# A change to a kernel

A Trainium2 kernel in raw Bass. Each change is traced through the code before it is run; then its result is given, and at the end why.

## The inputs

From the reference program:

~~~python
kernel_name = 'mk_gnn_preln_d2_gnn_r8_5cfd81'
~~~

The reference program's inputs, by name, type and shape:

~~~text
x: float32 [6250, 128]
src: int32 [206250]
dst: int32 [206250]
edge_attr_128: float32 [206250, 128]
edge_weight: float32 [206250]
L0_gnn_kernel: float32 [128, 128]
L0_gnn_bias: float32 [128]
L1_gnn_W_fwd: float32 [256, 128]
L1_gnn_b_fwd: float32 [128]
L1_gnn_W_back: float32 [256, 128]
L1_gnn_b_back: float32 [128]
L1_gnn_gamma: float32 [128]
L1_gnn_beta: float32 [128]
~~~

## The kernel

This version passes the check below. Parts that the changes do not touch are left out, as marked.

~~~python
from contextlib import ExitStack
import numpy as np
import concourse.bass as bass
from concourse import mybir
F32 = mybir.dt.float32
BF16 = mybir.dt.bfloat16
I16 = mybir.dt.int16
I32 = mybir.dt.int32
ALU = mybir.AluOpType
ACT = mybir.ActivationFunctionType
AX_X = mybir.AxisListType.X
N = 6250
E = 206250
F = 128
P = 128
NP, NT = 125, 50
J = 8
GE = P * J
NG = 2 * -(-E // (2 * GE))
EP = NG * GE
FULL = E // GE
EC = EP // P
ROWFULL, ROWTAIL = divmod(E, EC)
TAILP, TAILJ = divmod(E - FULL * GE, J)
PADKEY = N
SPARE = N + 1
ROWS = 6400
REC = 4
K = 4
LN_EPS = 1e-5
AGG_EPS = 1e-7
SLOPE = 0.01
WJ = 2 * J
SLOTS = 64
STEP = 4
NEAR = 16 * -(-(E // STEP + 1) // 16)
TILES = ROWS // P
HI = -(-N // P)
SUPER = TILES // 2
PAIRS = P
HH = 2 * HI
ROUND = 12582912.0
NODE_CUTS = (slice(0, 120), slice(120, NP))
EDGE_CUTS = (slice(0, 112), slice(112, ROWFULL))
def semaphores(nc, ctx, prefix):
    taken = []
    def sem(name):
        taken.append(nc.alloc_semaphore(prefix + name))
        return taken[-1]
    def clear():
        nc.clear_and_free_semaphores(taken)
        nc.all_engine_barrier()
    ctx.callback(clear)
    return sem
class Net:
    pass
def setup_and_degrees(nc, d):
    with ExitStack() as ctx:
        sb = lambda name, shape, dt=F32: ctx.enter_context(nc.sbuf_tensor(name, shape, dt))
        sem = semaphores(nc, ctx, "setup_")
        CUT = 10
# ... lines 62 to 67 left out
        rec = sb("rec", [P, NG, REC, J])
# ... lines 69 to 106 left out
        step = sem("step")
        stored = sem("stored")
        cleared = sem("cleared")
        AT, THEN = 20, 36
        SECTIONS = ((1, AT, "offsets"), (AT, THEN, "deviations"), (THEN, NG // 4, None))
        block = ctx.enter_context(nc.Block())
        @block.sync
        def _(sp):
# ... lines 115 to 139 left out
            sp.dma_start(groups(d.dst_offset), rel16[:]).then_inc(stored, 16)
            sp.dma_start(d.rec.rearrange("g p r -> p g r"), rec[:].rearrange("p g r j -> p g (r j)")).then_inc(stored, 16)
            sp.wait_ge(g_ready, 1)
            for cut in NODE_CUTS:
# ... lines 144 to 147 left out
        def _(pool):
            nc.gpsimd.memset(d.ident[:], 0.0).then_inc(ident_ready, 1)
            nc.gpsimd.memset(d.ones[:], 1.0).then_inc(iota_ready, 1)
            nc.gpsimd.iota(iota_i[:], pattern=[[1, P]], base=0, channel_multiplier=0).then_inc(iota_ready, 1)
            nc.gpsimd.iota(d.part_i[:], pattern=[[0, J]], base=0, channel_multiplier=1).then_inc(iota_ready, 1)
            pool.wait_ge(ident_ready, 1)
            nc.gpsimd.affine_select(out=d.ident[:], in_=d.ident[:], compare_op=ALU.not_equal, fill=1.0, base=0,
# ... lines 155 to 161 left out
        def _(act):
            act.wait_ge(x_in, 32)
            for t in range(NT):
                if t >= 2:
                    act.wait_ge(sums_ready, t - 1)
                nc.scalar.activation(scratch[:, t % 2, :], x[:, t, :], ACT.Copy, accum_out=stat[:, 0, t:t + 1]).then_inc(sums_ready, 1)
            act.wait_ge(mean_ready, 1)
            for t in range(NT):
                act.wait_ge(sums_ready, NT + t - 1)
                nc.scalar.activation(scratch[:, t % 2, :], x[:, t, :], ACT.Square, bias=stat[:, 0, t:t + 1], accum_out=stat[:, 1, t:t + 1]).then_inc(sums_ready, 1)
            act.wait_ge(var_ready, 1)
            nc.scalar.activation(stat[:, 2, :], stat[:, 1, :], ACT.Sqrt).then_inc(std_ready, 1)
# ... lines 174 to 179 left out
        def _(dve):
            count = [0]
            def link(ins):
                count[0] += 1
                ins.then_inc(done, 1)
                dve.wait_ge(done, count[0])
# ... lines 186 to 213 left out
            nc.vector.tensor_copy(w_parts[:, 2, :, :], twice(row_f[:]))
            nc.vector.tensor_copy(numbers[:], d.iota[:]).then_inc(parts_ready, 1)
            dve.wait_ge(parts_ready, 1)
            def offsets():
                dve.wait_ge(base_ready, 1)
                link(nc.vector.tensor_copy(base_b[:], spread[:, 0:NG]))
                nc.vector.tensor_copy(d.base_i[:], base_b[0:1, :])
                nc.vector.tensor_tensor(rel_f, dst_f, base_b[:].unsqueeze(2).to_broadcast([P, NG, J]), ALU.subtract).then_inc(rec_ready, 1)
                dve.wait_ge(rec_ready, 1)
                nc.vector.tensor_copy(rel16[:], rel_f).then_inc(rec_ready, 1)
# ... lines 224 to 228 left out
                dve.wait_ge(sums_ready, NT)
                nc.vector.tensor_scalar(stat[:, 0, :], stat[:, 0, :], -1.0 / F, None, ALU.mult).then_inc(mean_ready, 1)
            def deviations():
                dve.wait_ge(wide_summed, 1)
                nc.vector.tensor_scalar(d.windowed[:], spread[0:1, 256:257], 0.5, None, ALU.is_lt)
                dve.wait_ge(sums_ready, 2 * NT)
                nc.vector.tensor_scalar(stat[:, 1, :], stat[:, 1, :], 1.0 / F, LN_EPS, ALU.mult, ALU.add).then_inc(var_ready, 1)
                dve.wait_ge(std_ready, 1)
                link(nc.vector.reciprocal(stat[:, 1, :], stat[:, 2, :]))
                nc.vector.tensor_tensor(stat[:, 0, :], stat[:, 0, :], stat[:, 1, :], ALU.mult).then_inc(scale_ready, 1)
            def one_hots(i, h):
                n = 2 * i + h
                pair = lambda t, width: t[:, bass.ds(WJ * n, WJ), :].unsqueeze(2).to_broadcast([P, WJ, width // 2, 2])
                counted = lambda width: numbers[:, 0:width].rearrange("p (c two) -> p c two", two=2).unsqueeze(1).to_broadcast([P, WJ, width // 2, 2])
                for m, cols in enumerate((col_w[:, h, :, 3, :], col_hot[:, h, :, :])):
                    nc.vector.tensor_tensor(in_twos(cols), counted(NT), pair(col_of[:, m, :, :], NT), ALU.is_equal).then_inc(step, 1)
                    nc.vector.tensor_tensor(in_twos(row_hot[:, h, m, :, :]), counted(P), pair(row_of[:, m, :, :], P), ALU.is_equal)
                dve.wait_ge(step, 2 * n + 1)
                for part in range(3):
                    last = nc.vector.tensor_tensor(in_twos(col_w[:, h, :, part, :]), in_twos(col_w[:, h, :, 3, :]), pair(w_parts[:, part, :, :], NT), ALU.mult)
                last.then_inc(hot_ready, 1)
# ... lines 250 to 268 left out
            link(nc.vector.tensor_scalar(has_edge[:], deg[:], 0.0, None, ALU.is_gt))
            nc.vector.tensor_scalar(deg[:], deg[:], 1e-30, None, ALU.max).then_inc(var_ready, 1)
            dve.wait_ge(std_ready, 2)
            link(nc.vector.reciprocal(stat[:, 0, :], stat[:, 2, :]))
            link(nc.vector.tensor_tensor(d.dinv[:], stat[:, 0, :], has_edge[:], ALU.mult))
            dve.wait_ge(normed, NT)
            nc.vector.tensor_tensor(x[:], x[:], d.dinv[:].unsqueeze(2).to_broadcast([NP, NT, F]), ALU.mult).then_inc(g_ready, 1)
        @block.tensor
        def _(pe):
            def offsets():
                pe.wait_ge(rec_in, 16 * 3)
                pe.wait_ge(iota_ready, 3)
                nc.tensor.matmul(spread[:, 0:NG], d.ones[0:1, :], dst_f[0:1, :, 0], start=True, stop=True).then_inc(base_ready, 1)
                pe.wait_ge(wide_ready, 1)
                nc.tensor.matmul(spread[0:1, 256:257], wide[:, 2:3], d.ones[:, 0:1], start=True, stop=True).then_inc(wide_summed, 1)
            def chunks(i, h, first, last):
                pe.wait_ge(hot_ready, 2 * i + h + 1)
                for j in range(WJ):
                    ends = dict(start=first and j == 0, stop=last and j == WJ - 1)
                    nc.tensor.matmul(hist[:, 0:4 * NT], row_hot[:, h, 0, j, :], col_w[:, h, j, :, :].rearrange("p s n -> p (s n)"), **ends)
                    done_with = nc.tensor.matmul(hist_dst[:, 0:NT], row_hot[:, h, 1, j, :], col_hot[:, h, j, :], **ends)
                done_with.then_inc(hist_ready if last else hot_used, 1)
            chunks(0, 0, True, False)
            chunks(0, 1, False, False)
            for begin, end, then in SECTIONS:
                with pe.Fori(begin, end) as i:
                    chunks(i, 0, False, False)
                    chunks(i, 1, False, False)
                if then == "offsets":
                    offsets()
            chunks(NG // 4, 0, False, True)
def edge_pass(nc, d, name, rows_from, row_at, key_row, tables, weighted=False, attr=False, window_sums=False):
    width = tables[0].shape[1]
    windowed = row_at is None
    key_lin = (d.src_key, d.dst_key)[key_row]
    with ExitStack() as ctx:
        sb = lambda nm, shape, dt=F32: ctx.enter_context(nc.sbuf_tensor(f"{name}_{nm}", shape, dt))
        sem = semaphores(nc, ctx, name + "_")
        rec = sb("rec", [P, 2, REC, J])
        key_b = sb("key_b", [P, 2, P, J], I16)
        same = sb("same", [P, 2, J, P])
        earlier = sb("earlier", [P, J, P])
        before = sb("before", [P, J])
        to_f = sb("to_f", [P, J])
        to_i = sb("to_i", [P, 2, J], I32)
        pay = sb("pay", [P, 2, J, F])
        sums = sb("sums", [P, 2, J, width])
        if not windowed:
            at_i = sb("at_i", [P, 2, J], I32)
            rows = sb("rows", [P, 2, J, F])
        if attr:
            attrs = sb("attrs", [P, 2, J, F])
        if windowed:
            rel_b = sb("rel_b", [P, 2, P, J], BF16)
            window = sb("window", [P, 2, F])
            spread_hot = sb("spread_hot", [P, 2, J, P])
            sum_hot = sb("sum_hot", [P, 2, J, P])
        B = 4
        PAIR = J // 2
        bank, row_bank, win_bank = d.bank[0:B], d.bank[4:6], d.bank[6:8]
        rec_in = [sem(f"rec_in{h}") for h in range(2)]
        key_in = [sem(f"key_in{h}") for h in range(2)]
        at_in = [sem(f"at_in{h}") for h in range(2)]
        attr_in = [sem(f"attr_in{h}") for h in range(2)]
        tail_in = sem("tail_in")
        rel_in = [sem(f"rel_in{h}") for h in range(2)]
        window_in = [sem(f"window_in{h}") for h in range(2)]
        rows_in = [[sem(f"rows_in{h}_{j}") for j in range(J)] for h in range(2)] if not windowed else None
        spread_ready, same_ready, sum_ready = sem("spread_ready"), sem("same_ready"), sem("sum_ready")
        step, to_ready = sem("step"), sem("to_ready")
        row_ready = sem("row_ready")
        paid = sem("paid")
        summed = sem("summed")
        group_done = sem("group_done")
        window_added = sem("window_added")
        staged = sem("staged")
        turns, load_turns = sem("turns"), sem("load_turns")
        added = [sem(f"added{k}") for k in range(K)]
        per_table = J // K
        LAST = NG // 2 - 1
        block = ctx.enter_context(nc.Block())
        def loop(eng, half):
            half(0, 0, True)
            half(0, 1, True)
            with eng.Fori(1, LAST) as i:
                half(i, 0, False)
                half(i, 1, False)
            half(LAST, 0, False)
            half(LAST, 1, False)
        def group_at(g):
            return slice(g * GE, (g + 1) * GE) if isinstance(g, int) else bass.ds(g * GE, GE)
        @block.sync
        def _(sp):
            def half(i, h, first):
                g = 2 * i + h
                if not first:
                    sp.wait_ge(to_ready, g - 1)
                    sp.sem_inc(load_turns, 1)
                    sp.wait_ge(paid, J * (g - 1))
                    sp.sem_inc(load_turns, 1)
                everywhere = lambda a: a[group_at(g)].rearrange("(o e) -> o e", o=1).to_broadcast([P, GE])
                flat = lambda t: t[:, h, :, :].rearrange("p q j -> p (q j)")
                sp.dma_start(rec[:, h, :, :].rearrange("p r j -> p (r j)"),
                             d.rec[bass.ds(g, 1), :, :].rearrange("o p r -> (o p) r")).then_inc(rec_in[h], 16)
                if windowed:
                    sp.dma_start(flat(rel_b), everywhere(d.dst_offset)).then_inc(rel_in[h], 16)
                sp.dma_start(flat(key_b), everywhere(key_lin)).then_inc(key_in[h], 16)
                if not first:
                    sp.wait_ge(group_done, g - 1)
                    sp.sem_inc(load_turns, 1)
                if windowed:
                    base = sp.value_load(d.base_i[0:1, bass.ds(g, 1)], min_val=0, max_val=N)
                    sp.dma_start(window[:, h, :], rows_from[bass.ds(base, P), :]).then_inc(window_in[h], 16)
                if not windowed:
                    sp.dma_start(at_i[:, h, :], row_at[group_at(g)].rearrange("(p j) -> p j", j=J)).then_inc(at_in[h], 16)
                if attr and not (isinstance(g, int) and g == FULL):
                    sp.dma_start(flat(attrs), d.edge_attr[group_at(g), :].rearrange("(p j) f -> p (j f)", j=J)).then_inc(attr_in[h], 16)
                if attr and isinstance(g, int) and g == FULL:
                    at = g * GE + TAILP * J
                    sp.dma_start(flat(attrs[0:TAILP]), d.edge_attr[g * GE:at, :].rearrange("(p j) f -> p (j f)", j=J)).then_inc(attr_in[h], 16)
                    sp.dma_start(attrs[TAILP:TAILP + 1, h, 0:TAILJ, :].rearrange("p j f -> p (j f)"),
                                 d.edge_attr[at:E, :].rearrange("(p j) f -> p (j f)", p=1)).then_inc(tail_in, 16)
            loop(sp, half)
        @block.gpsimd
        def _(pool):
# ... lines 394 to 402 left out
                    pool.sem_inc(turns, 1)
                nc.gpsimd.indirect_dma_start(
                    out=rows[:, h, j, :], out_offset=None, in_=rows_from,
                    in_offset=bass.IndirectOffsetOnAxis(ap=at_i[:, h, j:j + 1], axis=0)).then_inc(rows_in[h][j], 16)
            def scatter(i, h, j, first):
                g = 2 * i + h
                if j == 0:
                    pool.wait_ge(to_ready, g + 1)
                if j % 2 == 0:
                    pool.wait_ge(staged, PAIR * g + j // 2 + 1)
                    for k in (j % K, j % K + 1):
                        if not (first and h == 0 and j < K):
                            pool.wait_ge(added[k], 16 * (per_table * g + j // K))
                    pool.sem_inc(turns, 1)
                nc.gpsimd.indirect_dma_start(
                    out=tables[j % K], out_offset=bass.IndirectOffsetOnAxis(ap=to_i[:, h, j:j + 1], axis=0),
                    in_=sums[:, h, j, :], in_offset=None, compute_op=ALU.add).then_inc(added[j % K], 16)
            for j in range(J):
                gather(0, 0, j, True)
            for j in range(J):
                gather(0, 1, j, True)
                scatter(0, 0, j, True)
            with pool.Fori(1, NG // 2) as i:
                for j in range(J):
                    gather(i, 0, j, False)
                    scatter(i - 1, 1, j, False)
                for j in range(J):
                    gather(i, 1, j, False)
                    scatter(i, 0, j, False)
            for j in range(J):
                scatter(LAST, 1, j, False)
            for k in range(K):
                pool.wait_ge(added[k], 16 * per_table * NG)
        @block.vector
        def _(dve):
            def add_window(g, h):
                dve.wait_ge(group_done, g + 1)
                base = dve.value_load(d.base_i[0:1, bass.ds(g, 1)], min_val=0, max_val=N)
                if not isinstance(g, int) or g > 0:
                    dve.wait_ge(window_added, g)
                at = bass.ds(base, P)
                nc.vector.tensor_tensor(d.attr_sums[:, at], d.attr_sums[:, at], win_bank[h][:, 0:P], ALU.add).then_inc(window_added, 1)
            def half(i, h, first):
                g = 2 * i + h
                dve.wait_ge(rec_in[h], 16 * (i + 1))
                if not first:
                    dve.wait_ge(group_done, g - 1)
                per_edge = lambda r: rec[:, h, r, :].unsqueeze(2).to_broadcast([P, J, P])
                by_chunk = lambda t: t[:, h, :, :].rearrange("p q j -> p j q")
                if windowed:
                    dve.wait_ge(rel_in[h], 16 * (i + 1))
                    nc.vector.tensor_tensor(spread_hot[:, h, :, :], by_chunk(rel_b), d.part[:, 0:1].unsqueeze(2).to_broadcast([P, J, P]), ALU.is_equal).then_inc(spread_ready, 1)
                dve.wait_ge(key_in[h], 16 * (i + 1))
                nc.vector.tensor_tensor(same[:, h, :, :], by_chunk(key_b), per_edge(key_row), ALU.is_equal).then_inc(same_ready, 1)
                if windowed:
                    nc.vector.tensor_tensor(sum_hot[:, h, :, :], d.iota[:].unsqueeze(1).to_broadcast([P, J, P]), per_edge(2),
                                            ALU.is_equal).then_inc(sum_ready, 1)
                dve.wait_ge(same_ready, g + 1)
                nc.vector.tensor_tensor(earlier[:], same[:, h, :, :], d.before_me[:].unsqueeze(1).to_broadcast([P, J, P]), ALU.mult).then_inc(step, 1)
                nc.vector.tensor_tensor(to_f[:], d.spare[:], rec[:, h, key_row, :], ALU.subtract)
                dve.wait_ge(step, 4 * g + 1)
                nc.vector.reduce_sum(before[:], earlier[:], AX_X).then_inc(step, 1)
                dve.wait_ge(step, 4 * g + 2)
                nc.vector.scalar_tensor_tensor(to_f[:], before[:], 0.0, to_f[:], ALU.is_gt, ALU.mult).then_inc(step, 1)
                dve.wait_ge(step, 4 * g + 3)
                nc.vector.tensor_tensor(to_f[:], to_f[:], rec[:, h, key_row, :], ALU.add).then_inc(step, 1)
                dve.wait_ge(step, 4 * g + 4)
                if not first:
                    for k in range(K):
                        dve.wait_ge(added[k], 16 * per_table * (g - 1))
                nc.vector.tensor_copy(to_i[:, h, :], to_f[:]).then_inc(to_ready, 1)
                dve.wait_ge(to_ready, g + 1)
                if windowed and not (first and h == 0):
                    add_window(g - 1, 1 - h)
            loop(dve, half)
            if windowed:
                add_window(NG - 1, 1)
        @block.tensor
        def _(pe):
            def half(i, h, first):
                g = 2 * i + h
                def spread(j):
                    if not windowed or j >= J:
                        return
                    if not (first and h == 0 and j < 2):
                        pe.wait_ge(paid, J * g + j - 1)
                    nc.tensor.matmul(row_bank[j % 2][:, 0:F], spread_hot[:, h, j, :], window[:, h, :], start=True, stop=True).then_inc(row_ready, 1)
                if windowed:
                    pe.wait_ge(spread_ready, g + 1)
                    pe.wait_ge(window_in[h], 16 * (i + 1))
                spread(0)
                spread(1)
                pe.wait_ge(same_ready, g + 1)
                if windowed:
                    pe.wait_ge(sum_ready, g + 1)
                    if not first:
                        pe.wait_ge(window_added, g - 1)
                if attr:
                    pe.wait_ge(attr_in[h], 16 * (i + 1))
                    if isinstance(i, int) and g == FULL:
                        pe.wait_ge(tail_in, 16)
                for j in range(J):
                    ends = dict(start=(j == 0), stop=(j == J - 1))
                    if window_sums:
                        nc.tensor.matmul(win_bank[h][:, 0:P], attrs[:, h, j, :], sum_hot[:, h, j, :], **ends)
                    pe.wait_ge(paid, J * g + j + 1)
                    if j % 2 == 0 and not (first and h == 0):
                        pe.wait_ge(staged, PAIR * (g - 1) + j // 2 + 1)
                    at = j % 2 * width
                    last = nc.tensor.matmul(bank[j // 2][:, at:at + F], same[:, h, j, :], pay[:, h, j, :], start=True, stop=True)
                    if attr:
                        last = nc.tensor.matmul(bank[j // 2][:, at + F:at + 2 * F], same[:, h, j, :], attrs[:, h, j, :], start=True, stop=True)
                    last.then_inc(summed, 1)
                    spread(j + 2)
                pe.wait_ge(summed, J * (g + 1))
                pe.sem_inc(group_done, 1)
            loop(pe, half)
        @block.scalar
        def _(act):
            def half(i, h, first):
                g = 2 * i + h
                def make_pay(j):
                    if j >= J:
                        return
                    if j == 0:
                        act.wait_ge(rec_in[h], 16 * (i + 1))
                        if not first:
                            act.wait_ge(group_done, g - 1)
                    if windowed:
                        act.wait_ge(row_ready, J * g + j + 1)
                        row = row_bank[j % 2][:, 0:F]
                    else:
                        act.wait_ge(rows_in[h][j], 16 * (i + 1))
                        row = rows[:, h, j, :]
                    if weighted:
                        nc.scalar.activation(pay[:, h, j, :], row, ACT.Copy, scale=rec[:, h, 3, j:j + 1]).then_inc(paid, 1)
                    else:
                        nc.scalar.copy(pay[:, h, j, :], row).then_inc(paid, 1)
                make_pay(0)
                for j in range(J):
                    make_pay(j + 1)
                    if j % 2 == 0:
                        continue
                    act.wait_ge(summed, J * g + j + 1)
                    if not first:
                        for k in (j % K - 1, j % K):
                            act.wait_ge(added[k], 16 * (per_table * (g - 2) + j // K + 1))
                    nc.scalar.copy(sums[:, h, j - 1:j + 1, :].rearrange("p j f -> p (j f)"), bank[j // 2][:, 0:2 * width]).then_inc(staged, 1)
            loop(act, half)
def gcn_nodes(nc, d):
    with ExitStack() as ctx:
        sb = lambda name, shape, dt=F32: ctx.enter_context(nc.sbuf_tensor("n1_" + name, shape, dt))
        sem = semaphores(nc, ctx, "n1_")
        HT = NT // 2
        PB = 3
        acc = sb("acc", [NP, NT, F])
        part = sb("part", [NP, PB, HT, F])
        x = sb("x", [NP, NT, F])
        scaled = sb("scaled", [NP, 2, F])
        accT = sb("accT", [F, 2, NP])
        squares = sb("squares", [NP, 2, F])
        w = sb("w", [F, F])
        bias = sb("bias", [NP, F])
        stat = sb("stat", [NP, 3, NT])
        EC = E // NP
        one = sb("one", [NP, EC])
        next_one = sb("next_one", [NP, EC])
        cnt_tp = sb("cnt_tp", [TILES, P])
        cnt_pt = sb("cnt_pt", [P, TILES])
        tile_cnt = sb("tile_cnt", [TILES, 1])
        tile_cnt_b = sb("tile_cnt_b", [TILES, P])
        after_me = sb("after_me", [P, P])
        start = sb("start", [P, TILES])
        near_row = sb("near_row", [P, TILES])
        near_row_i = sb("near_row_i", [P, TILES], I32)
        first_at = sb("first_at", [P, TILES])
        end_at = sb("end_at", [P, TILES])
        bad = sb("bad", [P, 2])
        near = sb("near", [P, TILES, SLOTS])
        hi = sb("hi", [P, TILES, SLOTS])
        outside = sb("outside", [P, TILES, SLOTS])
        place_bank, prod, small = d.bank[0:4], d.bank[5:7], d.bank[7]
        turned = (d.bank[4], d.bank[7])
        turned_at = lambda t: turned[t % 2][:, 0:NP]
        cnt_turn, start_bank, bad_sum = small[:, 0:TILES], small[:, P:P + TILES], small[0:1, 2 * P:2 * P + 1]
        batches = [(t, min(t + 4, SUPER)) for t in range(0, SUPER, 4)]
        acc_in = [sem(f"acc_in{r}") for r in range(2)]
        part_in = [sem(f"part_in{b}") for b in range(PB)]
        x_in, w_in, part_used, done = sem("x_in"), sem("w_in"), sem("part_used"), sem("done")
        turn_ready, accT_ready, prod_ready, prod_used = sem("turn_ready"), sem("accT_ready"), sem("prod_ready"), sem("prod_used")
# ... lines 593 to 603 left out
        def _(sp):
            def load_part(n):
                r, k = divmod(n, K)
                if n >= PB:
                    sp.wait_ge(part_used, n - PB + 1)
                for cut in NODE_CUTS:
                    sp.dma_start(part[cut, n % PB, :, :], half(nodes(d.tab_gcn[k]), r)[cut, :, 0:F]).then_inc(part_in[n % PB], 16)
            sp.dma_start(d.count_dst.rearrange("(p t) -> p t", p=NP), d.cnt_dst[:]).then_inc(cnt_stored, 16)
            for at, t in ((0, one), (1, next_one)):
                for cut in NODE_CUTS:
                    sp.dma_start(t[cut, :], d.dst_f[at:at + E].rearrange("(p c) -> p c", p=NP)[cut, :]).then_inc(dst_in, 16)
            for cut in NODE_CUTS:
                sp.dma_start(half(acc, 0)[cut], half(nodes(d.g), 0)[cut]).then_inc(acc_in[0], 16)
# ... lines 617 to 625 left out
            sp.dma_start(w[:], d.kernel).then_inc(w_in, 16)
            sp.dma_start(bias[:], d.bias.rearrange("(o f) -> o f", o=1).to_broadcast([NP, F])).then_inc(w_in, 16)
            for cut in NODE_CUTS:
                sp.dma_start(x[cut], nodes(d.x)[cut]).then_inc(x_in, 16)
# ... lines 630 to 643 left out
        def _(pool):
            pool.wait_ge(row_ready, 1)
            pool.sem_inc(turns, 1)
            for t in range(TILES):
                nc.gpsimd.indirect_dma_start(
                    out=near[:, t, :], out_offset=None, in_=d.near,
                    in_offset=bass.IndirectOffsetOnAxis(ap=near_row_i[:, t:t + 1], axis=0)).then_inc(near_in, 16)
        @block.vector
        def _(dve):
            count = [0]
            def link(ins):
                count[0] += 1
                ins.then_inc(done, 1)
                dve.wait_ge(done, count[0])
            def starts():
# ... lines 659 to 666 left out
                link(nc.vector.reduce_sum(tile_cnt[:], cnt_tp[:], AX_X))
                nc.vector.tensor_copy(tile_cnt_b[:], tile_cnt[:].to_broadcast([TILES, P])).then_inc(cnt_ready, 1)
                dve.wait_ge(cnt_turned, 1)
                nc.vector.tensor_copy(cnt_pt[:], cnt_turn).then_inc(cnt_copied, 1)
# ... lines 671 to 700 left out
            def add_up(r):
                dve.wait_ge(acc_in[r], 32)
                for n in range(r * K, (r + 1) * K):
                    dve.wait_ge(part_in[n % PB], 32 * (n // PB + 1))
                    nc.vector.tensor_tensor(half(acc, r), half(acc, r), part[:, n % PB, :, :], ALU.add).then_inc(part_used, 1)
                    dve.wait_ge(part_used, n + 1)
            def products(r):
                for t in range(r * HT, (r + 1) * HT):
                    dve.wait_ge(prod_ready, t + 1)
                    nc.vector.scalar_tensor_tensor(scaled[:, t % 2, :], prod[t % 2][0:NP, 0:F], d.dinv[:, t:t + 1], bias[:],
                                                   ALU.mult, ALU.add).then_inc(prod_used, 1)
                    dve.wait_ge(prod_used, t + 1)
                    nc.vector.scalar_tensor_tensor(x[:, t, :], scaled[:, t % 2, :], 0.0, x[:, t, :], ALU.max, ALU.add,
                                                   accum_out=stat[:, 0, t:t + 1]).then_inc(x1_ready, 1)
                dve.wait_ge(x1_ready, HT * (r + 1))
                here = slice(r * HT, (r + 1) * HT)
                nc.vector.tensor_scalar(stat[:, 0, here], stat[:, 0, here], -1.0 / F, None, ALU.mult).then_inc(mean_ready, 1)
            starts()
            add_up(0)
# ... lines 720 to 725 left out
            dve.wait_ge(squared, NT)
            nc.vector.tensor_scalar(stat[:, 1, :], stat[:, 1, :], 1.0 / F, LN_EPS, ALU.mult, ALU.add).then_inc(var_ready, 1)
            dve.wait_ge(std_ready, 1)
            link(nc.vector.reciprocal(stat[:, 1, :], stat[:, 2, :]))
            dve.wait_ge(mean_ready, 2)
            nc.vector.tensor_tensor(stat[:, 0, :], stat[:, 0, :], stat[:, 1, :], ALU.mult).then_inc(scale_ready, 1)
        @block.tensor
        def _(pe):
# ... lines 734 to 736 left out
            nc.tensor.matmul(start_bank, after_me[:], cnt_pt[:], start=True, stop=False)
            nc.tensor.matmul(start_bank, tile_cnt_b[:], after_me[0:TILES, 0:TILES], start=False, stop=True).then_inc(start_ready, 1)
            pe.wait_ge(bad_ready, 1)
            nc.tensor.matmul(bad_sum, bad[:, 0:1], d.ones[:, 0:1], start=True, stop=True).then_inc(bad_summed, 1)
            def turn(t):
                if t >= 2:
                    pe.wait_ge(accT_ready, t - 1)
                nc.tensor.transpose(turned_at(t), acc[:, t, :], d.ident[0:NP, 0:NP]).then_inc(turn_ready, 1)
            def tiles(r):
                pe.wait_ge(part_used, K * (r + 1))
                turn(r * HT)
                for t in range(r * HT, (r + 1) * HT):
                    if t + 1 < (r + 1) * HT:
                        turn(t + 1)
                    if t >= 2:
                        pe.wait_ge(prod_used, t - 1)
                    pe.wait_ge(accT_ready, t + 1)
                    nc.tensor.matmul(prod[t % 2][0:NP, 0:F], accT[:, t % 2, :], w[:], start=True, stop=True).then_inc(prod_ready, 1)
            pe.wait_ge(w_in, 32)
            tiles(0)
# ... lines 757 to 767 left out
        def _(act):
            def turns_of(r):
                for t in range(r * HT, (r + 1) * HT):
                    act.wait_ge(turn_ready, t + 1)
                    if t >= 2:
                        act.wait_ge(prod_ready, t - 1)
                    nc.scalar.copy(accT[:, t % 2, :], turned_at(t)).then_inc(accT_ready, 1)
            def square(r):
                act.wait_ge(mean_ready, r + 1)
                for t in range(r * HT, (r + 1) * HT):
                    if t >= 2:
                        act.wait_ge(squared, t - 1)
                    nc.scalar.activation(squares[:, t % 2, :], x[:, t, :], ACT.Square, bias=stat[:, 0, t:t + 1],
                                         accum_out=stat[:, 1, t:t + 1]).then_inc(squared, 1)
            turns_of(0)
            for n, (t0, t1) in enumerate(batches):
                for m, kept in enumerate((d.lo, d.hi)):
                    act.wait_ge(places_turned, 2 * n + m + 1)
                    nc.scalar.copy(kept[:, t0:t1, :].rearrange("p t q -> p (t q)"), place_bank[2 * m + n % 2][:, 0:(t1 - t0) * P]).then_inc(places_copied, 1)
            square(0)
            turns_of(1)
# ... lines 789 to 794 left out
def dense_sums(nc, d):
    with ExitStack() as ctx:
        sb = lambda nm, shape, dt=F32: ctx.enter_context(nc.sbuf_tensor("ds_" + nm, shape, dt))
        sem = semaphores(nc, ctx, "ds_")
        QN = WJ
        GOES = PAIRS // QN
        PB = 4
        BATCHES = PAIRS // PB
        PER_GO = QN // PB
        HB = 4
        BLOCKS = -(-HI // HB)
        CHUNK = 10
        CHUNKS = TILES // CHUNK
        POOL_CHUNKS = 2
# ... lines 809 to 820 left out
        B = len(pair_bank)
# ... lines 822 to 835 left out
        FIRST_GO = {1: 2, 2: 3, 4: 4, 5: 5, 6: 6, 8: 7}
        AHEAD_GO = {10: 0, 11: 1}
        wide = lambda b: min(HB, HI - b * HB)
        def cut_chunk(eng, ops, c, link):
            tiles = slice(c * CHUNK, (c + 1) * CHUNK)
            h1 = src_sums[:, c * CHUNK * F:(c + 1) * CHUNK * F].rearrange("p (t f) -> p t f", f=F)
            eng.wait_ge(h1_in[c], 16)
            link(ops.tensor_copy(parts[:, tiles, 0, :], h1))
            link(ops.tensor_tensor(h1, h1, parts[:, tiles, 0, :], ALU.subtract))
            link(ops.tensor_copy(parts[:, tiles, 1, :], h1))
            ops.tensor_tensor(parts[:, tiles, 2, :], h1, parts[:, tiles, 1, :], ALU.subtract).then_inc(parts_ready[c], 1)
            eng.wait_ge(parts_ready[c], 1)
            ops.memset(src_sums[:, c * CHUNK * F:(c + 1) * CHUNK * F], 0.0).then_inc(src_zeroed, 1)
        def loop(eng, pair_of_tiles, head=1, peeled=0):
            for i in range(head):
                pair_of_tiles(i, 0, i == 0, False)
                pair_of_tiles(i, 1, i == 0, False)
            last = SUPER // 2 - peeled
            with eng.Fori(head, last) as i:
                pair_of_tiles(i, 0, False, False)
                pair_of_tiles(i, 1, False, False)
            for i in range(last, SUPER // 2):
                pair_of_tiles(i, 0, False, False)
                pair_of_tiles(i, 1, False, False)
            pair_of_tiles(SUPER // 2, 0, False, True)
# ... lines 861 to 889 left out
            def link(ins):
                count[0] += 1
                ins.then_inc(cut, 1)
                pool.wait_ge(cut, count[0])
# ... lines 894 to 913 left out
        def _(dve):
            count = [0]
            def link(ins):
                count[0] += 1
                ins.then_inc(done, 1)
                dve.wait_ge(done, count[0])
            def one_hots(t, odd, go, first=False):
# ... lines 921 to 930 left out
                nc.vector.tensor_tensor(in_twos(lo_hot[:, go % 2, :, :]), counted(P), per_place(0, P), ALU.is_equal)
                nc.vector.tensor_tensor(in_twos(hi_hot[:, go % 2, :, :]), counted(HH), per_place(1, HH), ALU.is_equal).then_inc(hot_ready, 1)
            nc.vector.tensor_copy(ident_b[:], d.ident[:]).then_inc(ready, 1)
            link(nc.vector.tensor_copy(numbers[:], d.iota[:]))
# ... lines 935 to 958 left out
            def pairs(t, h, batch, first=False):
                go, at = divmod(batch, PER_GO)
                if at == 0:
                    pe.wait_ge(hot_ready, GOES * t + go + 1)
                if not (first and batch < B):
                    back = B if batch >= B else batch + BATCHES - max(n for n in range(BATCHES) if n % B == batch)
                    pe.wait_ge(pair_copied, BATCHES * t + batch - back + 1)
                for c in range(PB):
                    q = at * PB + c
                    last = nc.tensor.matmul(pair_bank[batch % B][:, c * HH:(c + 1) * HH], lo_hot[:, go % 2, q, :], hi_hot[:, go % 2, q, :],
                                            start=True, stop=True)
                last.then_inc(pair_ready, 1)
# ... lines 971 to 976 left out
                def turn(b):
                    if b >= BLOCKS:
                        return
                    u, v = BLOCKS * t + b, (BLOCKS * h + b) % 2
                    if not (first and h == 0 and b < 2):
                        pe.wait_ge(turn_copied, u - 1)
                    for half in range(2):
                        for k in range(wide(b)):
                            at = (half * HB + k) * P
                            ins = nc.tensor.transpose(turn_bank[v][:, at:at + P], counts[:, h, b * HB + k, half, :], ident_b[:])
                    ins.then_inc(turn_ready, 1)
# ... lines 988 to 1019 left out
        def _(act):
            def keep_counts(t, h, batch, first=False):
                if batch == 0 and not first:
                    act.wait_ge(back_ready, BLOCKS * (t - 1))
                act.wait_ge(pair_ready, BATCHES * t + batch + 1)
                to = counts[:, h, :, :, :].rearrange("p t b q -> p (t b) q")[:, :, batch * PB:(batch + 1) * PB]
                nc.scalar.copy(to, pair_bank[batch % B][:, 0:PB * HH].rearrange("p (c k) -> p k c", c=PB)).then_inc(pair_copied, 1)
            for batch in range(BATCHES):
                keep_counts(0, 0, batch, first=True)
            def copies(i, h, first, last):
                t = 2 * i + h
                def keep_turned(b):
                    if b >= BLOCKS:
                        return
                    u, v = BLOCKS * t + b, (BLOCKS * h + b) % 2
                    act.wait_ge(turn_ready, u + 1)
                    if not (first and h == 0 and b < 2):
                        act.wait_ge(back_ready, u - 1)
                    n = wide(b) * P
                    nc.scalar.copy(turned[:, v, :, 0:n], turn_bank[v].rearrange("p (b q) -> p b q", b=2)[:, :, 0:n]).then_inc(turn_copied, 1)
                keep_turned(0)
                for b in range(BLOCKS):
# ... lines 1042 to 1046 left out
                if not first:
                    act.wait_ge(row_stored[h], 16 * i)
                nc.scalar.copy(row_stage[:, h, :], row_bank[:, 0:2 * P]).then_inc(row_copied, 1)
            loop(act, copies)
def clear_tables(nc, tables):
    with ExitStack() as ctx:
        sem = semaphores(nc, ctx, "clear_")
        zeroed, cleared = sem("zeroed"), sem("cleared")
        CUT = 5
        zeros = ctx.enter_context(nc.sbuf_tensor("clear_zeros", [P, ROWS // P // CUT * 2 * F], F32))
        block = ctx.enter_context(nc.Block())
        @block.gpsimd
        def _(pool):
            nc.gpsimd.memset(zeros[:], 0.0).then_inc(zeroed, 1)
        @block.sync
        def _(sp):
            sp.wait_ge(zeroed, 1)
            for t in tables:
                view = t.rearrange("(p q r) c -> p q (r c)", p=P, q=CUT)
                for q in range(CUT):
                    sp.dma_start(view[:, q, :], zeros[:, 0:view.shape[2]]).then_inc(cleared, 16)
            sp.wait_ge(cleared, 16 * CUT * len(tables))
def turn_tables(nc, d, name, tables, outs):
    with ExitStack() as ctx:
        sb = lambda nm, shape, dt=F32: ctx.enter_context(nc.sbuf_tensor(f"{name}_{nm}", shape, dt))
        sem = semaphores(nc, ctx, name + "_")
        M = len(outs)
        part = sb("part", [P, K, M * F])
# ... lines 1075 to 1081 left out
        def _(sp):
            def block_of_rows(b):
                at = bass.ds(b * P, P)
                for k in range(K):
                    sp.dma_start(part[:, k, :], tables[k][at, 0:M * F]).then_inc(loaded, 16)
                sp.wait_ge(folded, M * (b + 1))
                sp.sem_inc(store_turns, 1)
                for m, out in enumerate(outs):
                    sp.dma_start(out[:, at], stage[:, m, :]).then_inc(stored, 16)
            block_of_rows(0)
            with sp.Fori(1, ROWS // P) as b:
# ... lines 1093 to 1095 left out
        def _(dve):
            with dve.Fori(0, ROWS // P) as b:
                dve.wait_ge(loaded, 16 * K * (b + 1))
                nc.vector.reduce_sum(total[:], part[:].rearrange("p k f -> p f k"), AX_X).then_inc(added, 1)
        @block.tensor
        def _(pe):
            with pe.Fori(0, ROWS // P) as b:
                pe.wait_ge(added, b + 1)
                for m in range(M):
                    last = nc.tensor.transpose(turn[m][:, 0:P], total[:, m * F:(m + 1) * F], d.ident[:])
                last.then_inc(turned, 1)
        @block.scalar
        def _(act):
            def keep(b, first):
                act.wait_ge(turned, b + 1)
                if not first:
                    act.wait_ge(stored, 16 * M * b)
                for m in range(M):
                    nc.scalar.copy(stage[:, m, :], turn[m][:, 0:P]).then_inc(folded, 1)
            keep(0, True)
            with act.Fori(1, ROWS // P) as b:
                keep(b, False)
def load_sums(nc, d):
    with ExitStack() as ctx:
        sem = semaphores(nc, ctx, "load_")
# ... lines 1121 to 1124 left out
        def _(sp):
            sp.dma_start(d.src_sums[:, 0:N], d.src_t[:, 0:N]).then_inc(loaded, 16)
            for h in range(2):
                sp.dma_start(d.src_attr_half(h), d.table_half(0, h)).then_inc(acc_in, 16)
            for k in range(1, K):
                for h in range(2):
                    if k >= 2:
                        sp.wait_ge(part_used, 2 * (k - 2) + h + 1)
                    sp.dma_start(d.part_half(h), d.table_half(k, h)).then_inc(part_in[h], 16)
            sp.wait_ge(part_used, 2 * (K - 1))
            sp.dma_start(d.attr_by_dst[:, 0:N], d.attr_t[:, 0:N]).then_inc(loaded, 16)
            sp.wait_ge(loaded, 32)
        @block.vector
        def _(dve):
            dve.wait_ge(acc_in, 32)
            for k in range(1, K):
                for h in range(2):
                    dve.wait_ge(part_in[h], 16 * k)
                    if k >= 2:
                        dve.wait_ge(part_used, 2 * (k - 2) + h + 1)
                    nc.vector.tensor_tensor(d.src_attr_half(h), d.src_attr_half(h), d.part_half(h), ALU.add).then_inc(part_used, 1)
def last_nodes(nc, d):
    with ExitStack() as ctx:
        sb = lambda name, shape, dt=F32: ctx.enter_context(nc.sbuf_tensor("n2_" + name, shape, dt))
        sem = semaphores(nc, ctx, "n2_")
# ... lines 1150 to 1162 left out
        B = len(prod)
        HT = NT // 2
        SKEW = HT + 4
# ... lines 1166 to 1176 left out
        def _(sp):
            for m, a in enumerate((d.w_back[F:2 * F, :], d.w_back[0:F, :], d.w_fwd[F:2 * F, :], d.w_fwd[0:F, :])):
                sp.dma_start(w[:, m, :], a).then_inc(w_in, 16)
            for m, a in enumerate((d.b_back, d.b_fwd, d.gamma, d.beta)):
                sp.dma_start(per_feature[:, m, :], a.rearrange("(o f) -> o f", o=1).to_broadcast([NP, F])).then_inc(w_in, 16)
            sp.dma_start(row_sums[:], d.row_t[:, 0:N]).then_inc(row_in, 16)
            for cut in NODE_CUTS:
# ... lines 1184 to 1192 left out
        def _(pool):
            pool.wait_ge(w_in, 16 * 8)
            pool.wait_ge(x1_in, 32)
            nc.gpsimd.tensor_tensor(x1[:], x1[:], per_feature[:, 3, :].unsqueeze(1).to_broadcast([NP, NT, F]), ALU.add).then_inc(beta_added, 1)
        @block.vector
        def _(dve):
            count = [0]
            def link(ins):
                count[0] += 1
                ins.then_inc(done, 1)
                dve.wait_ge(done, count[0])
# ... lines 1204 to 1206 left out
            def add_biases(t):
                dve.wait_ge(prod_ready, t + 1)
                nc.vector.scalar_tensor_tensor(biased[:, t % 2, :], per_feature[:, 0, :], d.cnt_src[:, t:t + 1], prod[t % B][0:NP, 0:F],
                                               ALU.mult, ALU.add).then_inc(prod_used, 1)
            for r in range(2):
                for t in range(r * HT, (r + 1) * HT):
                    add_biases(t)
                    dve.wait_ge(prod_used, t + 1)
                    nc.vector.scalar_tensor_tensor(agg[:, t, :], per_feature[:, 1, :], d.cnt_dst[:, t:t + 1], biased[:, t % 2, :],
                                                   ALU.mult, ALU.add).then_inc(agg_ready, 1)
                    dve.wait_ge(agg_ready, t + 1)
                    nc.vector.scalar_tensor_tensor(leaky[:, t % 2, :], agg[:, t, :], SLOPE, agg[:, t, :], ALU.mult, ALU.max).then_inc(leaky_ready, 1)
                    dve.wait_ge(leaky_ready, t + 1)
                    if t == 0:
                        dve.wait_ge(h1_in, 32)
                    nc.vector.scalar_tensor_tensor(agg[:, t, :], leaky[:, t % 2, :], per_count[:, t:t + 1], h1[:, t, :], ALU.mult, ALU.add,
                                                   accum_out=stat[:, 0, t:t + 1]).then_inc(sum_ready, 1)
                dve.wait_ge(sum_ready, HT * (r + 1))
                here = slice(r * HT, (r + 1) * HT)
                nc.vector.tensor_scalar(stat[:, 0, here], stat[:, 0, here], -1.0 / F, None, ALU.mult).then_inc(mean_ready, 1)
            dve.wait_ge(squared, NT)
            nc.vector.tensor_scalar(stat[:, 1, :], stat[:, 1, :], 1.0 / F, LN_EPS, ALU.mult, ALU.add).then_inc(var_ready, 1)
            dve.wait_ge(std_ready, 1)
            link(nc.vector.reciprocal(stat[:, 1, :], stat[:, 2, :]))
            dve.wait_ge(mean_ready, 2)
            nc.vector.tensor_tensor(stat[:, 0, :], stat[:, 0, :], stat[:, 1, :], ALU.mult).then_inc(scale_ready, 1)
            dve.wait_ge(beta_added, 1)
            dve.wait_ge(scale_ready, 1)
# ... lines 1235 to 1237 left out
            for n, r in enumerate((1, 0)):
                if r == 0:
                    dve.wait_ge(normed, HT)
                nc.vector.tensor_tensor(half(agg, r), half(agg, r), per_feature[:, 2, :].unsqueeze(1).to_broadcast([NP, HT, F]), ALU.mult).then_inc(scaled, 1)
                dve.wait_ge(scaled, n + 1)
                nc.vector.tensor_tensor(half(agg, r), half(agg, r), half(x1, r), ALU.add).then_inc(out_ready, 1)
        @block.tensor
        def _(pe):
            def turn(t):
                if t >= NT:
                    return
                if t >= 2:
                    pe.wait_ge(turn_copied, t - 1)
                nc.tensor.transpose(turned[t % 2][:, 0:NP], d.src_attr[:, t, :], d.ident[0:NP, 0:NP]).then_inc(turn_ready, 1)
# ... lines 1252 to 1267 left out
            def square(t):
                act.wait_ge(mean_ready, t // HT + 1)
                if t >= 2:
                    act.wait_ge(squared, t - 1)
                nc.scalar.activation(squares[:, t % 2, :], agg[:, t, :], ACT.Square, bias=stat[:, 0, t:t + 1],
                                     accum_out=stat[:, 1, t:t + 1]).then_inc(squared, 1)
# ... lines 1274 to 1287 left out
def program(nc, d):
    dram = lambda name, shape, dt=F32: nc.dram_tensor(name, shape, dt).ap()
# ... lines 1290 to 1293 left out
    d.rec = dram("edge_records", (NG, P, REC * J))
# ... lines 1295 to 1301 left out
    with ExitStack() as ctx:
        sb = lambda name, shape, dt=F32: ctx.enter_context(nc.sbuf_tensor(name, shape, dt))
# ... lines 1304 to 1308 left out
        d.iota = sb("iota", [P, P])
        d.part_i = sb("part_i", [P, J], I32)
        d.part = sb("part", [P, J])
        d.before_me = sb("before_me", [P, P])
# ... lines 1313 to 1318 left out
        d.bank = [ctx.enter_context(nc.psum_tensor(f"bank{b}", [P, 512], F32)) for b in range(8)]
        with nc.sbuf_tensor("attr_sums", [F, ROWS], F32) as d.attr_sums:
# ... lines 1321 to 1327 left out
        with ExitStack() as inner:
            wide = lambda name, shape: inner.enter_context(nc.sbuf_tensor(name, shape, F32))
# ... lines 1330 to 1332 left out
            HT = NT // 2
# ... lines 1334 to 1347 left out
INPUTS = {"x": "x", "src": "src", "dst": "dst", "edge_attr_128": "edge_attr", "edge_weight": "w", "L0_gnn_kernel": "kernel",
          "L0_gnn_bias": "bias", "L1_gnn_W_fwd": "w_fwd", "L1_gnn_b_fwd": "b_fwd", "L1_gnn_W_back": "w_back",
          "L1_gnn_b_back": "b_back", "L1_gnn_gamma": "gamma", "L1_gnn_beta": "beta"}
def kernel(**inputs):
# ... lines 1352 to 1356 left out
    for name, short in INPUTS.items():
        a = np.ascontiguousarray(inputs[name])
        arrays[f"in_{name}"] = a
        d.__dict__[short] = nc.dram_tensor(f"in_{name}", a.shape, mybir.dt.from_np(a.dtype), kind="ExternalInput").ap()
    d.out = nc.dram_tensor("out", (N, F), F32, kind="ExternalOutput").ap()
# ... lines 1362 to 1364 left out
~~~

## The check

Each version is built for the chip and then run in the instruction-level simulator with its race detector on. The run must end, and the outputs must be finite and agree with the reference within bounds. A version can fail by a data race, a semaphore race, a deadlock, NaN or inf, wrong values, a read of memory that it has not written, or a refusal by the build. The simulator fills memory that was never written with NaN and refuses most reads of bytes that still belong to an earlier tile.

## Change 1, to the kernel above

~~~diff
--- before.py
+++ after.py
@@ -326,6 +326,7 @@
         B = 4
         PAIR = J // 2
         bank, row_bank, win_bank = d.bank[0:B], d.bank[4:6], d.bank[6:8]
+        iota_ps, before_me_ps = win_bank[0][:, P:2 * P], win_bank[1][:, P:2 * P]
         rec_in = [sem(f"rec_in{h}") for h in range(2)]
         key_in = [sem(f"key_in{h}") for h in range(2)]
         at_in = [sem(f"at_in{h}") for h in range(2)]
@@ -335,7 +336,7 @@
         window_in = [sem(f"window_in{h}") for h in range(2)]
         rows_in = [[sem(f"rows_in{h}_{j}") for j in range(J)] for h in range(2)] if not windowed else None
         spread_ready, same_ready, sum_ready = sem("spread_ready"), sem("same_ready"), sem("sum_ready")
-        step, to_ready = sem("step"), sem("to_ready")
+        step, to_ready, consts = sem("step"), sem("to_ready"), sem("consts")
         row_ready = sem("row_ready")
         paid = sem("paid")
         summed = sem("summed")
@@ -442,6 +443,9 @@
                     dve.wait_ge(window_added, g)
                 at = bass.ds(base, P)
                 nc.vector.tensor_tensor(d.attr_sums[:, at], d.attr_sums[:, at], win_bank[h][:, 0:P], ALU.add).then_inc(window_added, 1)
+            nc.vector.tensor_copy(iota_ps, d.iota[:]).then_inc(consts, 1)
+            nc.vector.tensor_copy(before_me_ps, d.before_me[:]).then_inc(consts, 1)
+            dve.wait_ge(consts, 2)
             def half(i, h, first):
                 g = 2 * i + h
                 dve.wait_ge(rec_in[h], 16 * (i + 1))
@@ -451,22 +455,24 @@
                 by_chunk = lambda t: t[:, h, :, :].rearrange("p q j -> p j q")
                 if windowed:
                     dve.wait_ge(rel_in[h], 16 * (i + 1))
-                    nc.vector.tensor_tensor(spread_hot[:, h, :, :], by_chunk(rel_b), d.part[:, 0:1].unsqueeze(2).to_broadcast([P, J, P]), ALU.is_equal).then_inc(spread_ready, 1)
+                    nc.vector.tensor_scalar(spread_hot[:, h, :, :], by_chunk(rel_b), d.part[:, 0:1], None, ALU.is_equal).then_inc(spread_ready, 1)
                 dve.wait_ge(key_in[h], 16 * (i + 1))
-                nc.vector.tensor_tensor(same[:, h, :, :], by_chunk(key_b), per_edge(key_row), ALU.is_equal).then_inc(same_ready, 1)
+                for j in range(J):
+                    last = nc.vector.tensor_scalar(same[:, h, j, :], key_b[:, h, :, j], rec[:, h, key_row, j:j + 1], None, ALU.is_equal)
+                last.then_inc(same_ready, 1)
                 if windowed:
-                    nc.vector.tensor_tensor(sum_hot[:, h, :, :], d.iota[:].unsqueeze(1).to_broadcast([P, J, P]), per_edge(2),
+                    nc.vector.tensor_tensor(sum_hot[:, h, :, :], iota_ps.unsqueeze(1).to_broadcast([P, J, P]), per_edge(2),
                                             ALU.is_equal).then_inc(sum_ready, 1)
-                dve.wait_ge(same_ready, g + 1)
-                nc.vector.tensor_tensor(earlier[:], same[:, h, :, :], d.before_me[:].unsqueeze(1).to_broadcast([P, J, P]), ALU.mult).then_inc(step, 1)
                 nc.vector.tensor_tensor(to_f[:], d.spare[:], rec[:, h, key_row, :], ALU.subtract)
-                dve.wait_ge(step, 4 * g + 1)
-                nc.vector.reduce_sum(before[:], earlier[:], AX_X).then_inc(step, 1)
-                dve.wait_ge(step, 4 * g + 2)
+                for j in range(J):
+                    last = nc.vector.scalar_tensor_tensor(earlier[:, j, :], key_b[:, h, :, j], rec[:, h, key_row, j:j + 1], before_me_ps,
+                                                          ALU.is_equal, ALU.mult, accum_out=before[:, j:j + 1])
+                last.then_inc(step, 1)
+                dve.wait_ge(step, 3 * g + 1)
                 nc.vector.scalar_tensor_tensor(to_f[:], before[:], 0.0, to_f[:], ALU.is_gt, ALU.mult).then_inc(step, 1)
-                dve.wait_ge(step, 4 * g + 3)
+                dve.wait_ge(step, 3 * g + 2)
                 nc.vector.tensor_tensor(to_f[:], to_f[:], rec[:, h, key_row, :], ALU.add).then_inc(step, 1)
-                dve.wait_ge(step, 4 * g + 4)
+                dve.wait_ge(step, 3 * g + 3)
                 if not first:
                     for k in range(K):
                         dve.wait_ge(added[k], 16 * per_table * (g - 1))
~~~

### Trace

1. The hunks, in order.
- Hunk 1: new names `iota_ps` = `win_bank[0][:, P:2 * P]` (bank 6, columns 128 to 255) and `before_me_ps` = `win_bank[1][:, P:2 * P]` (bank 7, same columns).
- Hunk 2: new semaphore `consts`.
- Hunk 3: two VectorE copies fill `iota_ps` and `before_me_ps`, then `dve.wait_ge(consts, 2)`.
- Hunk 4a: `spread_hot` by `tensor_scalar` with pointer `d.part[:, 0:1]`.
- Hunk 4b: `same` by eight `tensor_scalar`, and the last increments `same_ready`.
- Hunk 4c: `sum_hot` reads `iota_ps`.
- Hunk 4d: `dve.wait_ge(same_ready, g + 1)`, the `earlier` multiply and the `reduce_sum` give way to eight `scalar_tensor_tensor` reading `before_me_ps`, with `accum_out=before[:, j:j + 1]`.
- Hunk 4e: `step` counts go from 4g+n to 3g+n.

2. Constants and hunks 1 to 3. GE = 1024, NG = 2·ceil(206250/2048) = 202, LAST = 100. The slices are [128, 128] fp32, like `d.iota` and `d.before_me`, so the PSUM writes have a 4-byte dtype. Both copies precede `dve.wait_ge(consts, 2)`, which precedes every read of the new names. `consts` reaches exactly 2 from one engine and is freed through `taken`. TensorE's first write to bank 6 follows `pe.wait_ge(sum_ready, 1)`, and VectorE raises that after the `consts` wait, so the copies are ordered before it. The writers of `d.iota` and `d.before_me` and the calls of `edge_pass` lie in lines left out.

3. Does a matmul destroy the constants? The window matmul writes `win_bank[h][:, 0:P]` with `start=(j == 0)`. The Trainium skill, "PSUM — Partial Sum Buffer", states that such a matmul clears the written-bits of the bank and leaves the data of unwritten bytes readable. Columns 128 to 255 keep their values.

4. Operands. `sum_hot` and each `scalar_tensor_tensor` take one tensor input from PSUM, the number the same page allows. The pointer scalars `d.part[:, 0:1]` and `rec[:, h, key_row, j:j + 1]` are single fp32 scalars of shape [128, 1]. All operands start at partition 0. `key_b[:, h, :, j]` is [128, 128] with step 8, which is slice j of `by_chunk(key_b)`. Whether the builder takes a bf16 or int16 stream with an fp32 pointer is not printed. The engine converts both to fp32, and keys up to 6251 are exact.

5. Values. `same[p, h, j, q]` = (key_b[p, h, q, j] == rec[p, h, key_row, j]) as before. `earlier[:, j, :]` = that comparison times `before_me`, and `before[:, j]` is its sum along q, assuming the accumulator adds. The passing lines accumulate with op1 = `ALU.add`, and here op1 is `ALU.mult`. The Trainium skill does not say which operation the accumulator uses, so this stays open.

6. `step` per group: three increments (last `scalar_tensor_tensor`, the `is_gt`, the add). For g = 0 the waits are 1, 2, 3. For g = 1 they are 4, 5, 6. For g = 201 they are 604, 605, 606, and 3·202 = 606. Each wait follows its increment directly, so the counts agree.

7. The removed `dve.wait_ge(same_ready, g + 1)`. VectorE no longer reads `same`. TensorE keeps `pe.wait_ge(same_ready, g + 1)`, still one increment per group. SyncE reloads `key_b[:, h]`, `rel_b[:, h]` and `rec[:, h]` for g after `to_ready` ≥ g − 1. That increment sits on the `to_i` copy of group g − 2, issued behind three `step` waits, the last of which comes later in VectorE's strict FIFO queue than those reads. The write of `before` in group g+1 follows `dve.wait_ge(to_ready, g + 1)`, which is later than its read in group g. These reuses are covered.

8. Bank 6: can VectorE read `iota_ps` while TensorE accumulates into `win_bank[0][:, 0:P]`? This concerns a pass with `window_sums` true and `windowed` true.
- TensorE group 0 (h = 0) waits `spread_ready` ≥ 1, `window_in[0]`, `same_ready` ≥ 1, `sum_ready` ≥ 1 and `attr_in[0]`. It then issues eight window matmuls into bank 6, spaced by `paid` waits. `group_done` reaches 1 only after `summed` ≥ 8.
- VectorE, after raising `sum_ready` to 1, finishes group 0 and enters group 1 with `first` true. Its waits there are `rec_in[1]`, `rel_in[1]` and `key_in[1]`, and `dve.wait_ge(group_done, g - 1)` is skipped. It then reads `iota_ps` for `sum_hot[:, 1]`.
- The first wait on TensorE's group 0 is `dve.wait_ge(group_done, g + 1)` in `add_window(0, 0)`, at the end of half 1, after that read.
- Nothing orders the group-1 read of bank 6 against the group-0 matmuls. The columns differ (128 to 255 against 0 to 127), but both cover all four quadrants. The skill's PSUM page states that two engines on the same bank and quadrant collide even at disjoint columns. This is a bank conflict.

9. Middle and last trips on bank 6. For g = 51, VectorE holds `group_done` ≥ 50, meaning groups 0 to 49 are done. TensorE's group 50 has h = 0 and writes bank 6, so the overlap recurs. For g = 201, `group_done` ≥ 200 leaves group 200 on bank 6 unordered. For even g, VectorE ran `add_window(g − 2, 0)` at the end of half g − 1, and TensorE's group g waits `sum_ready` ≥ g + 1, so that read is closed from both sides.

10. Bank 7 and `before_me_ps`. In group 1, VectorE raises `sum_ready` to 2 and then issues the eight reads of bank 7. TensorE's group 1, released by `sum_ready` ≥ 2, writes `win_bank[1][:, 0:P]`. No TensorE wait there names `step` or `to_ready`, so these are unordered as well. For g = 2, VectorE holds `group_done` ≥ 1 only, while group 1 writes bank 7: a second conflict, on even trips. For g = 3, `pe.wait_ge(window_added, 2)` is met at the end of VectorE half 2, before the group-3 reads.

11. Reach. Within `edge_pass` the old VectorE code touched banks 6 and 7 only in `add_window`, behind `group_done` ≥ g + 1. `add_window` reads `win_bank[h]` in every windowed pass, and the only writer in `edge_pass` of the columns it reads is the `window_sums` matmul, so a windowed pass has that writer. The flags actually passed, and whether the data selects the windowed pass through `d.windowed`, are in `program`, which is left out. In a pass without `window_sums` no other engine in the printed lines touches banks 6 and 7, and no conflict arises.

12. Forecast. Counts, initialisation and operand rules close. The fault met first is the unordered pair in group 1: VectorE's read of `iota_ps` against TensorE's group-0 accumulation in bank 6. The `before_me_ps` reads against bank 7 follow. No semaphore orders these on any schedule, and they repeat over 202 groups. Provided the windowed pass with window sums runs, the expected failure is a PSUM bank conflict reported as a data race.

Verdict before the run: it fails with a data race (chance of passing: 20 in 100).

### Result

The version failed with a data race.

~~~text
PsumBankConflict: PSUM bank conflict (core 0): DVE READ(bank6) and the earlier PE WRITE(bank6) both use PSUM bank 6, partitions 0-31, and nothing orders them: the earlier instruction is PE instruction #3249 and engine DVE is only synchronized with PE instructions through #3234.
Prior Instruction I-1966 :  PE Matmult out=[dt.float32@bank6_set:[[512, 128], [1, 128]]] in=[dt.float32@gw_sum_hot_set+384:[[2048, 128], [1, 128]], dt.float32@gw_attrs_set+384:[[2048, 128], [1, 128]]] start_tensor_calc=False stop_tensor_calc=False tile_size=(128, 128) tile_position=(0, 0) 
Current Instruction I-1644 : DVE TensorTensor out=[dt.float32@gw_sum_hot_set+1024:[[2048, 128], [1, 1024]]] in=[dt.float32@bank6_set+128:[[512, 128], [0, 8], [1, 128]], dt.float32@gw_rec_set+48:[[64, 128], [1, 8], [0, 128]]] op=AluOpType.is_equal  update:S[gw_sum_ready]++1
~~~

## Trying a fix

Step 8 found it: the read of `iota_ps` into `gw_sum_hot_set+1024` (h = 1) meets the group-0 window matmul, slot 3 (`+384`), in bank 6. Step 10 names bank 7's twin. The constants need a bank TensorE leaves alone; one window bank frees bank 7.

~~~diff
--- before.py
+++ after.py
@@ -326,6 +326,6 @@
         B = 4
         PAIR = J // 2
-        bank, row_bank, win_bank = d.bank[0:B], d.bank[4:6], d.bank[6:8]
-        iota_ps, before_me_ps = win_bank[0][:, P:2 * P], win_bank[1][:, P:2 * P]
+        bank, row_bank, win_bank = d.bank[0:B], d.bank[4:6], (d.bank[6], d.bank[6])
+        iota_ps, before_me_ps = d.bank[7][:, 0:P], d.bank[7][:, P:2 * P]
         rec_in = [sem(f"rec_in{h}") for h in range(2)]
         key_in = [sem(f"key_in{h}") for h in range(2)]
@@ -502,6 +502,6 @@
                 if windowed:
                     pe.wait_ge(sum_ready, g + 1)
-                    if not first:
-                        pe.wait_ge(window_added, g - 1)
+                    if not (first and h == 0):
+                        pe.wait_ge(window_added, g)
                 if attr:
                     pe.wait_ge(attr_in[h], 16 * (i + 1))
~~~

Bank 7 now has only VectorE. In bank 6, group g's matmuls wait for `window_added` ≥ g, raised by `add_window(g - 1, 1 - h)`, which itself waits for `group_done` ≥ g. VectorE reaches that add without needing TensorE's group g, so no cycle closes. The last wait is 201, within 202 increments. Step 5's open point remains: if `accum_out` does not add under `ALU.mult`, values will be wrong. A pass is more likely than not. Chance of passing: 77 in 100.

The patched version passed the check.

The check passed; the patched version was not run on a chip. The patch cures the fault. It keeps both PSUM constants and gives up the double-buffered window: group g's window matmuls, and the matmuls queued behind them, no longer overlap VectorE's `before` and `to_i` work for group g, nor the window add of group g − 1. The run agrees with `accum_out` adding under `ALU.mult`, but tests neither hunk alone. Only whether `before` is above 0 is used, so an accumulator that kept the largest value would serve too, and the try's "values will be wrong" is too strong. Its "need a bank TensorE leaves alone" is too strict: ordering each read against the matmuls by semaphores would also meet the rule. "group-0" fits the message's numbers: the printed setup block issues 101 × 32 + 2 = 3234 matmuls, and group 0's slot-3 window matmul is the fifteenth after them, #3249.

## Why change 1 failed

The rule comes from the Trainium skill, "PSUM — Partial Sum Buffer", and the check enforces it: two engines on one bank and quadrant must be ordered, even at disjoint columns.

Before the change VectorE touched these banks, within `edge_pass`, only in `add_window`, protected by `dve.wait_ge(group_done, g + 1)` and `pe.wait_ge(window_added, g - 1)`.

A run on a chip would go wrong whenever the two accesses overlap: that page gives `PSUM_COLLISION`, status 1004, and mostly wrong read data.

The trace in hindsight. Step 8 decided it. Step 12's "repeat over 202 groups" is false: group 0's reads are ordered by `sum_ready`. Bank 6 conflicts in the 101 odd groups, and bank 7 in groups 1 to 201.

Step 11 rested on left-out `program`; the message shows that the windowed pass ran with window sums. Step 2 rested on unprinted writers of `d.iota` and `d.before_me`. The build accepted step 4's operands. The patched version keeps step 5's `accum_out` lines, so its pass shows, for the simulator only, that `before` serves the `is_gt` test, not that the accumulator adds. Step 10's bank 7 conflict was not reported, and the patched version lacks it. Step 3's claim was not run to an end: the patched version has no matmul in the constants' bank during the pass.

To carry over. When a change parks a constant in spare columns of a PSUM bank, list every other engine's access to that bank and run the waits for each loop parity. Every new access needs semaphores or an all-engine barrier ordering it against those that share a quadrant of the bank with it, or a bank, or quadrants of one, that no other engine touches.
